# A change to a kernel

A Trainium2 kernel in raw Bass for eight cores. Each change is traced through the code before it is run; then its result is given, and at the end why.

## The inputs

The reference program's inputs, by name, type and shape, before any split over the cores:

~~~text
x: float32 [2, 512, 1024]
ctx_4096: float32 [2, 1024, 1024]
L0_attn_Wq: float32 [1024, 1024]
L0_attn_Wk: float32 [1024, 1024]
L0_attn_Wv: float32 [1024, 1024]
L0_attn_Wo: float32 [1024, 1024]
L0_xattn_x1_scale: float32 [1]
L0_xattn_x1_zp: float32 [1]
L0_xattn_x2_scale: float32 [1]
L0_xattn_x2_zp: float32 [1]
L0_ffn_gate_w: float32 [2752, 1024]
L0_ffn_up_w: float32 [2752, 1024]
L0_ffn_down_w: float32 [1024, 2752]
L0_ffn_gate_a: float32 [16, 1024]
L0_ffn_gate_b: float32 [2752, 16]
L0_ffn_up_a: float32 [16, 1024]
L0_ffn_up_b: float32 [2752, 16]
L0_ffn_down_a: float32 [16, 2752]
L0_ffn_down_b: float32 [1024, 16]
~~~

## The kernel

This version passes the check below. Parts that the changes do not touch are left out, as marked.

~~~python
import numpy as np
import concourse.bass as bass
from concourse import mybir
F32 = mybir.dt.float32
F32R = mybir.dt.float32r
BF16 = mybir.dt.bfloat16
FP16 = mybir.dt.float16
ALU = mybir.AluOpType
ACT = mybir.ActivationFunctionType
AX = mybir.AxisListType
NCORES = 8
P = 128
BATCH, SEQ, D = 2, 512, 1024
NK = D // P
KC = SEQ // P
NH, HD = 32, 32
HG = P // HD
NG = NH // HG
HALF = 512
HH = HALF // HD
FH = 2752
NM = (FH + P - 1) // P
RANK = 16
R3 = 96
EPS = 1e-5
SM_SCALE = np.float32(1.0) / np.sqrt(np.float32(HD))
P_SCALE = 8192.0
ROUND = float(1.5 * 2 ** 23)
QMID, QMAX = 128.0, 255.0
KCH = 4
NB = (FH + HALF - 1) // HALF
LASTW = FH - (NB - 1) * HALF
DW = D + RANK
DCOL = ((0, 346, 346), (346, 348, 348), (694, 346, 330))
LAST_BANKS = (2, 0, 1)
TURN_T2, FIRST_LORA = 9, 3
SLOT = 2 * DW
PROJ = [(kind, h, i) for kind, h in (("v", 0), ("q", 0), ("v", 1), ("q", 1), ("k", 0), ("k", 1)) for i in range(2)]
K0 = 8
O0 = len(PROJ)
NATT = O0 + 4
def _ffn_chunks():
# ... lines 43 to 60 left out
FFN, GATE, UP, DOWN = _ffn_chunks()
NCH = NATT + len(FFN)
NW = 5
BASE_RAW = 5
EXT_RAW = 8
LOW = ["G" if c < 2 or O0 <= c < NATT else "V" for c in range(NCH)]
RAW_CYCLE = ["e4", "b1", "e0", "e1", "e2", "e3", "b2", "b3", "e5", "e6", "e7", "b4", "b0"]
def raw_slot(c):
    return f"b{c % BASE_RAW}" if c < NATT else RAW_CYCLE[(c - NATT) % len(RAW_CYCLE)]
RAW_USERS = {}
for _c in range(NCH):
    RAW_USERS.setdefault(raw_slot(_c), []).append(_c)
def low_count(c):
    return sum(e == LOW[c] for e in LOW[:c + 1])
QUARTERS = 4
SCORE_LAG, TURN_LAG, AV_LAG = 7, 9, 10
SUM_LAG, NORM_LAG = 14, 15
HIGH_SLOT = {O0 - 1: 2, O0: 16, O0 + 1: 20, O0 + 2: 24, O0 + 3: 28, O0 + 4: 36, O0 + 5: 40}
OUT_SLOT = [32, 33, 34, 35, 38, 39, 42, 45]
RESIDUAL_SLOT = [36, 37]
KEY_SLOTS = QUARTERS * NG
NSLOT = OUT_SLOT[-1] + 1
WARM = (140, 20, 65)
def at_slot(i, lag):
    n = (i - lag) // HG
    return n if (i - lag) % HG == 0 and 0 <= n < NG else None
def scored(i):
    first = i - SCORE_LAG
    return (first, first + 1) if first % 2 == 0 and 0 <= first < NH else ()
def loaded_count(c):
    users = RAW_USERS[raw_slot(c)]
    return sum(32 if K0 <= n < O0 else 16 for n in users[:users.index(c) + 1])
UNITS = [(0, 0), (0, 1), (1, 0), (1, 1), (0, 2), (0, 3), (1, 2), (1, 3)]
UNITS += [(c, t) for c in range(2, NCH) if not K0 <= c < O0 for t in range(KC if c in (4, 5) else 1)]
def used_count(c, t=None):
    return max(i for i, unit in enumerate(UNITS) if unit[0] == c and t in (None, unit[1])) + 1
def project_count(kind, h, t):
    return used_count(PROJ.index((kind, h, 1)), t)
def wait(eng, sem, count):
    if count > 0:
        eng.wait_ge(sem, count)
class Memory:
    def __init__(self, nc, start):
        self.nc, self.top = nc, start
    def new(self, name, shape, dt):
        size = int(np.prod(shape[1:])) * (2 if dt in (BF16, FP16) else 4)
        at = self.top
        self.top += -(-size // 32) * 32
        return self.nc.alloc_sbuf_tensor_at(name, shape, dt, offset=at), at
    def over(self, at, name, shape, dt):
        return self.nc.alloc_sbuf_tensor_at(name, shape, dt, offset=at)
def build_program(nc):
    x_in = nc.dram_tensor("x", (KC, P, D), F32, kind="ExternalInput").ap()
    ctx_in = nc.dram_tensor("ctx", (NK, P, D), F32, kind="ExternalInput").ap()
    tab_in = nc.dram_tensor("tab", (P, P + 2 * HD + 2 * KC * HD), F32, kind="ExternalInput").ap()
    quant_in = nc.dram_tensor("quant", (4,), F32, kind="ExternalInput").ap()
    watt = nc.dram_tensor("watt", (NATT, P, KCH, HALF), F32, kind="ExternalInput").ap()
    wgu = nc.dram_tensor("wgu", (2 * 2 * (NB - 1), P, KCH, HALF), F32, kind="ExternalInput").ap()
    wgl = nc.dram_tensor("wgl", (2, P, KCH, 2 * LASTW), F32, kind="ExternalInput").ap()
    wdown = nc.dram_tensor("wdown", (NM, P, DW), F32, kind="ExternalInput").ap()
    gu_a = nc.dram_tensor("gu_a", (P, NK, R3), F32, kind="ExternalInput").ap()
    gu_b = nc.dram_tensor("gu_b", (R3, 2, FH), F32, kind="ExternalInput").ap()
    down_b = nc.dram_tensor("down_b", (R3, D), F32, kind="ExternalInput").ap()
    out = nc.dram_tensor("out", (P, D), F32, kind="ExternalOutput").ap()
    mem = Memory(nc, 1152)
    xT_hi, at_region = mem.new("xT_hi", [P, NK, SEQ], F32R)
    xT_lo, _ = mem.new("xT_lo", [P, NK, SEQ], F32R)
# ... lines 128 to 130 left out
    kT_hi, _ = mem.new("kT_hi", [P, 2, SEQ], F32R)
    kT_lo, _ = mem.new("kT_lo", [P, 2, SEQ], F32R)
    vp[1], at_v1 = mem.new("vp1", [P, KC, HH, 3 * HD], BF16)
    NCR = 3
# ... lines 135 to 140 left out
    for i in range(BASE_RAW):
        one, at = mem.new(f"base_raw{i}", [P, SLOT], F32)
        base_raw.append(one)
        base_lo.append(mem.over(at, f"base_lo{i}", [P, SLOT], F32R))
    w_hi, _ = mem.new("w_hi", [P, NW, SLOT], F32R)
    q2, at_q2 = mem.new("q2", [P, NK, D], BF16)
    gb_st = [mem.over(at_q2 + 8 * HALF * i, f"gb_st{i}", [R3, 2, HALF], F32R) for i in range(2)]
# ... lines 148 to 153 left out
    NPT = 3
    pT_hi, at_pT = mem.new("pT_hi", [P, NPT, KC * P], FP16)
    pT_lo, _ = mem.new("pT_lo", [P, NPT, KC * P], FP16)
    NPROB = 3
    prob, _ = mem.new("prob", [P, NPROB, SEQ], F32)
    c_raw = [mem.over(at_pT + 4 * D * i, f"c_raw{i}", [P, D], F32) for i in range(NCR)]
    assert 4 * D * NCR <= 4 * NPT * KC * P + 4 * NPROB * SEQ
    xtile = [mem.over(at_v1 + 4 * D * t if t < 3 else at_keys, f"xtile{t}", [P, D], F32) for t in range(KC)]
    assert 4 * D * 3 <= 2 * KC * HH * 3 * HD and 4 * D <= 8 * SEQ
    a_raw = mem.over(at_pT, "a_raw", [P, NK, R3], F32)
# ... lines 164 to 168 left out
    gb_raw = [mem.over(at_rope + 8 * HALF * i, f"gb_raw{i}", [R3, 2, HALF], F32) for i in range(2)]
    xres, _ = mem.new("xres", [P, D], F32)
    attn, at_attn = mem.new("attn", [P, D], F32)
    xn = mem.over(at_attn, "xn", [P, D], F32)
# ... lines 173 to 177 left out
    NHT = HALF // P
    hT_hi = mem.over(at_aT, "hT_hi", [P, 2, NHT, P], F32R)
    hT_lo = mem.over(at_aT_lo, "hT_lo", [P, 2, NHT, P], F32R)
    colsum, _ = mem.new("colsum", [P, D], F32)
# ... lines 182 to 184 left out
    tab, _ = mem.new("tab_sb", [P, P + 2 * HD + 2 * KC * HD], F32)
    ident_b, _ = mem.new("ident_b", [P, P], BF16)
    ones, _ = mem.new("ones", [P, P], BF16)
    t2, _ = mem.new("t2", [P, R3], F32)
    t2_st, _ = mem.new("t2_st", [R3, P], F32R)
    scal, _ = mem.new("scal", [P, 13], F32)
    stats, _ = mem.new("stats", [P, KC + 2, 2, 6], F32)
    mv, _ = mem.new("mv", [P, KC + 2, 2], F32)
    var, _ = mem.new("var", [P, KC + 2], F32)
    dev, _ = mem.new("dev", [P, KC + 2], F32)
    rstd, _ = mem.new("rstd", [P, KC + 2], F32)
    newt, _ = mem.new("newt", [P, KC + 2], F32)
    neg_max, _ = mem.new("neg_max", [P, NH], F32)
    sums, _ = mem.new("sums", [P, NH], F32)
    rinv, _ = mem.new("rinv", [P, NH], F32)
    warm, _ = mem.new("warm", [P, 2], F32)
    eps, _ = mem.new("eps", [P, 1], F32)
    unround, _ = mem.new("unround", [P, 1], F32)
    shift, _ = mem.new("shift", [P, KC + 2], F32)
    ident = tab[:, 0:P]
    cos_q, sin_q = tab[:, P:P + HD], tab[:, P + HD:P + 2 * HD]
    cos_sin_k = tab[:, P + 2 * HD:].rearrange("p (s t d) -> p s t d", s=2, d=HD)
    swap = [(d + HD // 2) % HD for d in range(HD)]
    S1, Z1, S2, Z2, R1, R2, D1, D2, S12, S12D1, KDD, CSC, CBI = (scal[:, i:i + 1] for i in range(13))
    bank = [nc.alloc_psum_tensor(f"bank{i}", [P, HALF], F32) for i in range(8)]
    def raw(c):
        s = raw_slot(c)
        return (base_raw if s[0] == "b" else ext_raw)[int(s[1:])]
    def low(c):
        s = raw_slot(c)
        return (base_lo if s[0] == "b" else ext_lo)[int(s[1:])]
    def high_count(c):
        return (w_hi_made, c) if c else (first_hi_made, 1)
    def chunk_done(c):
        return (keys_made, 2 * (c - K0) + 2) if K0 <= c < O0 else (used, used_count(c))
    def width(c):
        if c < NATT:
            return KCH * HALF
        kind, b, _ = FFN[c - NATT]
        return {"g": KCH * HALF, "u": KCH * HALF, "gu": KCH * 2 * LASTW}.get(kind, 2 * DW)
    def chunk_source(c):
        if c < NATT:
            return watt[c]
        kind, b, i = FFN[c - NATT]
        if kind in "gu" and kind != "gu":
            return wgu[4 * b + 2 * (kind == "u") + i]
        return wgl[i] if kind == "gu" else None
    sem = nc.alloc_semaphore
    x_loaded = [[sem(f"x_loaded{t}_{h}") for h in range(2)] for t in range(KC)]
    tab_loaded, quant_loaded = sem("tab_loaded"), sem("quant_loaded")
    c_loaded = [sem(f"c_loaded{i}") for i in range(NCR)]
    raw_loaded = {s: sem(f"raw_loaded_{s}") for s in RAW_USERS}
    a_loaded, db_loaded = sem("a_loaded"), sem("db_loaded")
    gb_loaded = [sem(f"gb_loaded{i}") for i in range(2)]
    stored = sem("stored")
    first_hi_made, w_hi_made, used = sem("first_hi_made"), sem("w_hi_made"), sem("used")
    low_made = {"V": sem("low_made_vector"), "G": sem("low_made_pool")}
    dve_seq, const_made, eps_made, scal_made = (sem(n) for n in ("dve_seq", "const_made", "eps_made", "scal_made"))
    ln_var, ln_dev, ln_rstd = sem("ln_var"), sem("ln_dev"), sem("ln_rstd")
    ln_x = [sem("ln_x_by_vector"), sem("ln_x_by_scalar")]
    x_turned, x_hi_made, x_lo_made = sem("x_turned"), sem("x_hi_made"), sem("x_lo_made")
    rope_ab, rope_c = sem("rope_ab"), sem("rope_c")
    angles_made, angles_turned, rope_k_made, keys_made, k_swapped, k_sin, k_cos, k_sum, k_hi, k_lo = (sem(n) for n in (
        "angles_made", "angles_turned", "rope_k_made", "keys_made", "k_swapped", "k_sin", "k_cos", "k_sum", "k_hi", "k_lo"))
    rope_turned, rope_hi, rope_lo = sem("rope_turned"), sem("rope_hi"), sem("rope_lo")
    v1_made, v_rest, v2_made, v3_made = (sem(n) for n in ("v1_made", "v_rest", "v2_made", "v3_made"))
    c_scaled, c_rounded, c_coded = sem("c_scaled"), sem("c_rounded"), sem("c_coded")
    score_done, max_made, exp_done = sem("score_done"), sem("max_made"), sem("exp_done")
    p_turned, p_hi_made, p_lo_made, av_done = (sem(n) for n in ("p_turned", "p_hi_made", "p_lo_made", "av_done"))
# ... lines 254 to 266 left out
    X_BANK = [(6, 7), (4, 5)]
    Q_BANK = [4, 7]
    S_BANK = [4, 5]
    O_BANK = 7
    Y_BANK = [0, 1]
    P_BANK = [6, 2]
    A_BANK = 3
    C_BANK = [2, 3]
    D_BANK = [5, 6, 7]
    L_BANK = [5, 6, 0]
    H_BANK = 4
    def p_bank(i):
        return P_BANK[i % 2]
    def gate_bank(b):
        return 2 * (b % 2)
    def up_bank(b):
        return 2 * (b % 2) + (b < NB - 1)
    def block_width(b):
        return HALF if b < NB - 1 else LASTW
    block = nc.Block()
    with block:
        @block.sync
        def _(sp):
            def load_chunk(c):
                s = raw_slot(c)
                n = RAW_USERS[s].index(c)
                if n > 0:
                    sp.wait_ge(*chunk_done(RAW_USERS[s][n - 1]))
                elif s[0] == "e":
                    i = int(s[1:])
                    if i <= 3:
                        sp.wait_ge(keys_made, NG)
                    if i in (3, 4):
                        sp.wait_ge(av_done, HH)
                    elif i == 5:
                        sp.wait_ge(score_done, NH)
                        sp.wait_ge(av_done, HH)
                    elif i > 5:
                        sp.wait_ge(av_done, NH)
                src = chunk_source(c)
                if K0 <= c < O0:
                    pair = c - K0
                    at = slice(2 * P * (pair % 2), 2 * P * (pair % 2 + 1))
                    for i in range(2):
                        sp.dma_start(raw(c)[:, 8 * P * i:8 * P * (i + 1)].rearrange("p (k c) -> p k c", k=KCH),
                                     watt[K0 + 2 * (pair // 2) + i][:, :, at]).then_inc(raw_loaded[s], 16)
                elif src is not None:
                    sp.dma_start(raw(c)[:, 0:width(c)], src.rearrange("p k c -> p (k c)")).then_inc(raw_loaded[s], 16)
                else:
                    _, b, i = FFN[c - NATT]
                    m = NHT * b + 2 * i
                    sp.dma_start(raw(c)[:, :].rearrange("p (m c) -> p m c", m=2),
                                 wdown[m:m + 2].rearrange("m p c -> p m c")).then_inc(raw_loaded[s], 16)
            def load_context(i):
                wait(sp, c_coded, i - NCR + 1)
                sp.dma_start(c_raw[i % NCR][:, :], ctx_in[i]).then_inc(c_loaded[i % NCR], 16)
            def load_gu_b(b):
                n = block_width(b)
                if b < 2:
                    sp.wait_ge(rope_turned, 2)
                else:
                    sp.wait_ge(gb_lo, b - 1)
                sp.dma_start(gb_raw[b % 2][:, :, 0:n], gu_b[:, :, b * HALF:b * HALF + n]).then_inc(gb_loaded[b % 2], 16)
            for t in range(KC):
                for h in range(2):
                    cols = slice(h * HALF, (h + 1) * HALF)
                    sp.dma_start((xtile[t] if t else xres)[:, cols], x_in[t][:, cols]).then_inc(x_loaded[t][h], 16)
                if t == 1:
                    sp.dma_start(tab[:, :], tab_in).then_inc(tab_loaded, 16)
                    load_chunk(0)
                    load_chunk(1)
            load_chunk(2)
            sp.dma_start(scal[:, 0:4], quant_in.partition_broadcast(P)).then_inc(quant_loaded, 16)
            load_chunk(3)
            for i in range(NCR):
                load_context(i)
            for c in range(4, 9):
                load_chunk(c)
            load_context(NCR)
# ... lines 346 to 351 left out
            load_gu_b(1)
            after_attention = NATT + RAW_CYCLE.index("e6")
            for c in range(NATT, NCH):
                if c == after_attention:
                    sp.wait_ge(av_done, NH)
                    sp.dma_start(a_raw[:, :, :], gu_a).then_inc(a_loaded, 16)
                if c == NATT + len(RAW_CYCLE):
                    sp.wait_ge(prod_done, 2)
                    sp.dma_start(db_raw[:, :], down_b).then_inc(db_loaded, 16)
                for b in range(2, NB):
                    if c == min(GATE[b] - 8 + len(RAW_CYCLE), NCH - 1):
                        load_gu_b(b)
                load_chunk(c)
            for i, j in enumerate(LAST_BANKS):
                at, _, n = DCOL[j]
                sp.wait_ge(y_done, i + 1)
                sp.dma_start(out[:, at:at + n], xres[:, at:at + n]).then_inc(stored, 16)
            sp.wait_ge(stored, 16 * len(DCOL))
        @block.tensor
        def _(pe):
            def weights_hi(c):
                pe.wait_ge(*high_count(c))
            def weights_lo(c):
                pe.wait_ge(low_made[LOW[c]], low_count(c))
            def weights(c, n):
                return (w_hi[:, c % NW, 0:KCH * n].rearrange("p (k c) -> p k c", k=KCH),
                        low(c)[:, 0:KCH * n].rearrange("p (k c) -> p k c", k=KCH))
            def product(c, dst, s_hi, s_lo, n, start, stop, parts=(0, 1, 2)):
                hi, lo = weights(c, n)
                for part in parts:
                    s, w = ((s_hi, hi), (s_lo, hi), (s_hi, lo))[part]
                    if part == 2:
                        weights_lo(c)
                    for k in range(KCH):
                        last = pe.matmul(dst, s(k), w[:, k, :], start=(start and part == 0 and k == 0),
                                         stop=(stop and part == 2 and k == KCH - 1))
                return last
            def project(c, t, parts=(0, 1, 2)):
                kind, h, i = PROJ[c]
                dst = bank[Q_BANK[h] if kind == "q" else t][:, :]
                last = product(c, dst, lambda k: xT_hi[:, KCH * i + k, t * P:(t + 1) * P],
                               lambda k: xT_lo[:, KCH * i + k, t * P:(t + 1) * P], HALF, i == 0, i == 1, parts)
                if 2 in parts:
                    last.then_inc(used, 1)
            def turn_x(t):
                for h in range(2):
                    pe.wait_ge(ln_x[t % 2], 2 * (t // 2) + h + 1)
                    wait(pe, x_lo_made, 2 * (t - 2) + h + 1 if t >= 2 else 0)
                    for k in range(KCH):
                        last = pe.transpose(bank[X_BANK[t % 2][h]][:, k * P:(k + 1) * P],
                                            xtile[t][:, (KCH * h + k) * P:(KCH * h + k + 1) * P], ident)
                    last.then_inc(x_turned, 1)
            def project_keys(g, quarter):
                c = K0 + g // 2
                if quarter == 0:
                    weights_hi(c)
                    if g < 2:
                        pe.wait_ge(v_rest, KC + g + 1)
                    else:
                        pe.wait_ge(k_lo, g - 1)
                hi, lo = (w.rearrange("p (k c) -> p k c", k=NK)
                          for w in (w_hi[:, c % NW, 0:KCH * HALF], low(c)[:, 0:KCH * HALF]))
                steps = [(w, x, k) for w, x in ((hi, xT_hi), (hi, xT_lo), (lo, xT_hi)) for k in range(NK)]
                n = len(steps) // QUARTERS
# ... lines 416 to 423 left out
            def turn_angles():
                pe.wait_ge(angles_made, 2)
                for i in range(2):
                    for t in range(KC):
                        last = pe.transpose(bank[5 + i][:, t * P:(t + 1) * P],
                                            angles[:, i, t, :, :].rearrange("p j d -> p (j d)"), ident)
                    last.then_inc(angles_turned, 1)
            def turn_rope(h):
                pe.wait_ge(rope_c, h + 1)
                for g in range(HALF // P):
                    last = pe.transpose(bank[Q_BANK[h]][:, g * P:(g + 1) * P],
                                        rope[:, h, 0, g * P:(g + 1) * P], ident)
                last.then_inc(rope_turned, 1)
            def score(pair):
# ... lines 438 to 442 left out
                for n, (q, k) in enumerate(((qT_hi, kT_hi), (qT_hi, kT_lo), (qT_lo, kT_hi))):
                    for i in pair:
                        rows = slice(HD * (i % HG), HD * (i % HG + 1))
                        last = pe.matmul(bank[S_BANK[i % 2]][:, :], q[rows, g, :], k[rows, g % 2, :],
                                         start=(n == 0), stop=(n == 2))
                        if n == 2:
                            last.then_inc(score_done, 1)
            def turn_prob(i):
                pe.wait_ge(exp_done, i + 1)
                wait(pe, p_lo_made, i - 1)
                if i == 1:
                    pe.wait_ge(v_rest, 2 * KC)
                for c in range(KC):
                    last = pe.transpose(bank[p_bank(i)][:, c * P:(c + 1) * P],
                                        prob[:, i % NPROB, c * P:(c + 1) * P], ident)
                last.then_inc(p_turned, 1)
            def attend(i):
# ... lines 460 to 467 left out
                for c in range(KC):
                    high = (pT_hi, 3 * HD)
                    low = (pT_lo, 2 * HD)
                    for part, n in ((high, low) if c == 0 else (low, high)):
                        last = pe.matmul(dst[:, 0:n], part[:, i % NPT, c * P:(c + 1) * P], vp[i // HH][:, c, i % HH, 0:n],
                                         start=(c == 0 and n == 3 * HD), stop=(c == KC - 1 and n == 3 * HD))
                last.then_inc(av_done, 1)
            def turn_attn(g):
                pe.wait_ge(o_normed, g + 1)
                if g == 0:
                    pe.wait_ge(v_rest, 2 * KC)
                wait(pe, a_lo_made, g)
                pe.transpose(bank[A_BANK][:, 0:P], attn[:, g * P:(g + 1) * P], ident).then_inc(a_turned, 1)
            def output_product(g):
# ... lines 482 to 484 left out
                for h in range(2):
                    c, k = O0 + 2 * (g // KCH) + h, g % KCH
                    if k == 0:
                        weights_hi(c)
                        weights_lo(c)
                    hi, lo = weights(c, HALF)
                    for part, (a, w) in enumerate(((aT_hi, hi), (aT_lo, hi), (aT_hi, lo))):
                        last = pe.matmul(bank[Y_BANK[h]][:, :], a[:, g, :], w[:, k, :], start=(g == 0 and part == 0),
                                         stop=(g == NG - 1 and part == 2))
                    if k == KCH - 1:
                        last.then_inc(used, 1)
            def add_residual(h):
                pe.wait_ge(x_loaded[0][h], 16)
                pe.matmul(bank[Y_BANK[h]][:, :], ident, xres[:, h * HALF:(h + 1) * HALF], start=False, stop=False)
            def column_sums(h, part):
                for k in range(KCH * part, KCH * (part + 1)):
                    last = pe.matmul(bank[S_BANK[h]][:, :], ones[:, :], q2[:, k, h * HALF:(h + 1) * HALF],
                                     start=(k == 0), stop=(k == NK - 1))
                if part == 1:
                    last.then_inc(col_done, 1)
            def keep_warm(n, idle_bank):
                for _ in range(n):
                    pe.matmul(bank[idle_bank][:, 0:P], ones[:, :], ones[:, :], start=True, stop=True)
            pe.wait_ge(const_made, 1)
            keep_warm(WARM[0], 0)
            pe.wait_ge(tab_loaded, 16)
            turn_x(0)
            slot = 0
            turn_x(1)
            for pair in ((0, 1), (2, 3)):
                for c in range(2):
                    for t in pair:
                        pe.wait_ge(x_hi_made, 2 * t + PROJ[c][2] + 1)
                        weights_hi(c)
                        project(c, t, (0,))
                        pe.wait_ge(x_lo_made, 2 * t + PROJ[c][2] + 1)
                        project(c, t, (1,))
                for c in range(2):
                    for t in pair:
                        project(c, t, (2,))
                    if pair[0] == 0:
                        turn_x(2 + c)
            for c in range(2, K0):
                weights_hi(c)
                if PROJ[c][0] == "q":
                    project(c, 0)
# ... lines 531 to 540 left out
            for i in range(NSLOT):
# ... lines 542 to 553 left out
                if i in RESIDUAL_SLOT:
                    add_residual(RESIDUAL_SLOT.index(i))
                if i in OUT_SLOT:
                    output_product(OUT_SLOT.index(i))
                if i == OUT_SLOT[-2] + 1:
                    pe.wait_ge(c_coded, NK)
# ... lines 560 to 563 left out
            column_sums(1, 1)
            keep_warm(WARM[1], 2)
            for h in range(2):
                pe.wait_ge(coded, h + 1)
# ... lines 568 to 571 left out
            for h in range(2):
# ... lines 573 to 582 left out
                last.then_inc(prod_done, 1)
            keep_warm(WARM[2], 7)
            for h in range(2):
                pe.wait_ge(ln_x[0], KC + h + 1)
# ... lines 587 to 590 left out
            def lora_inputs():
                pe.wait_ge(ga_lo, 1)
                pe.wait_ge(x3_lo_made, 2)
                for n, (a, xT) in enumerate(((a_hi, x3T_hi), (a_hi, x3T_lo), (a_lo, x3T_hi))):
                    for k in range(NK):
                        last = pe.matmul(bank[6][0:R3, 0:P], a[:, k, :], xT[:, k, :],
                                         start=(n == 0 and k == 0), stop=(n == 2 and k == NK - 1))
                last.then_inc(t_done, 1)
            def gate_or_up(b, first, dst, n, parts):
                for i in range(2):
                    c = first + i
                    weights_hi(c)
                    for part in range(3):
                        if first == GATE[0] and part < 2:
                            pe.wait_ge((x3_hi_made, x3_lo_made)[part], i + 1)
                        last = product(c, dst[:, 0:n], lambda k: x3T_hi[:, KCH * i + k, :],
                                       lambda k: x3T_lo[:, KCH * i + k, :], n, i == 0, False, (part,))
                    if i == 0:
                        last.then_inc(used, 1)
# ... lines 610 to 621 left out
            def turn_hidden(b):
                pe.wait_ge(hid_made, b + 1)
                wait(pe, h_lo_made, b)
                n = block_width(b)
                for m in range(-(-n // P)):
                    rows = min(P, n - m * P)
                    last = pe.transpose(bank[H_BANK][0:rows, m * P:(m + 1) * P], hid[:, m * P:m * P + rows], ident)
                last.then_inc(h_turned, 1)
            def turn_t2():
                pe.wait_ge(t2_made, 1)
                pe.transpose(bank[H_BANK][0:R3, 0:P], t2[:, :], ident).then_inc(t2_turned, 1)
            def lora_term(j):
                at, _, n = DCOL[j]
                pe.matmul(bank[L_BANK[j]][:, 0:n], t2_st[:, :], db_st[:, at:at + n],
                          start=(j == 2), stop=True).then_inc(lora_done, 1)
# ... lines 637 to 681 left out
        def _(act):
            def split_high(c):
                s = raw_slot(c)
                act.wait_ge(raw_loaded[s], loaded_count(c))
                if c >= NW:
                    act.wait_ge(*chunk_done(c - NW))
                nc.scalar.activation(w_hi[:, c % NW, 0:width(c)], raw(c)[:, 0:width(c)], ACT.Copy).then_inc(w_hi_made, 1)
            def split_quarter(c, j):
                s = raw_slot(c)
                n = width(c) // 4
                if j == 0:
                    act.wait_ge(raw_loaded[s], loaded_count(c))
                    act.wait_ge(*chunk_done(c - NW))
                last = nc.scalar.activation(w_hi[:, c % NW, j * n:(j + 1) * n], raw(c)[:, j * n:(j + 1) * n], ACT.Copy)
                if j == 3:
                    last.then_inc(w_hi_made, 1)
            def root(k, n, m=1):
                act.wait_ge(ln_var, k)
                nc.scalar.activation(dev[:, n:n + m], mv[:, n:n + m, 1], ACT.Sqrt, bias=eps[:, :]).then_inc(ln_dev, 1)
            def normalise(t):
                act.wait_ge(ln_rstd, t // 2 + 1)
                for h in range(2):
                    cols = slice(h * HALF, (h + 1) * HALF)
                    nc.scalar.activation(xtile[t][:, cols], xtile[t][:, cols], ACT.Identity, scale=rstd[:, t:t + 1],
                                         bias=shift[:, t:t + 1]).then_inc(ln_x[1], 1)
            def x_high(t):
                for h in range(2):
                    act.wait_ge(x_turned, 2 * t + h + 1)
                    nc.scalar.activation(xT_hi[:, KCH * h:KCH * (h + 1), t * P:(t + 1) * P],
                                         bank[X_BANK[t % 2][h]][:, :].rearrange("p (k t) -> p k t", k=KCH),
                                         ACT.Copy).then_inc(x_hi_made, 1)
            def rope_high(h):
                act.wait_ge(rope_turned, h + 1)
                nc.scalar.activation(qT_hi[:, KCH * h:KCH * (h + 1), :],
                                     bank[Q_BANK[h]][:, :].rearrange("p (g t) -> p g t", g=KCH),
                                     ACT.Copy).then_inc(rope_hi, 1)
            def keys_high(g):
                act.wait_ge(k_sum, g + 1)
                wait(act, score_done, HG * (g - 1))
                nc.scalar.activation(kT_hi[:, g % 2, :], bank[g % 2][:, :], ACT.Copy).then_inc(k_hi, 1)
            def value_first(v):
                h, t = v // KC, v % KC
                act.wait_ge(used, project_count("v", h, t))
                nc.scalar.activation(vp[h][:, t, :, 0:HD],
                                     bank[t][:, :].rearrange("p (h d) -> p h d", d=HD), ACT.Copy).then_inc(v1_made, 1)
            def context_affine(i):
                act.wait_ge(c_loaded[i % NCR], 16 * (i // NCR + 1))
                nc.scalar.activation(c_raw[i % NCR][:, :], c_raw[i % NCR][:, :], ACT.Relu,
                                     scale=R2, bias=Z2).then_inc(c_scaled, 1)
            def context_code(i):
                act.wait_ge(c_rounded, i + 1)
                nc.scalar.activation(q2[:, i, :], c_raw[i % NCR][:, :], ACT.Identity, bias=unround[:, :]).then_inc(c_coded, 1)
            def exponent(i):
                act.wait_ge(max_made, i + 1)
                wait(act, p_turned, i - NPROB + 1)
                nc.scalar.activation(prob[:, i % NPROB, :], bank[S_BANK[i % 2]][:, :], ACT.Exp, bias=neg_max[:, i:i + 1],
                                     accum_out=sums[:, i:i + 1]).then_inc(exp_done, 1)
            def prob_high(i):
                act.wait_ge(p_turned, i + 1)
                wait(act, av_done, i - NPT + 1)
                nc.scalar.activation(pT_hi[:, i % NPT, :], bank[p_bank(i)][:, :], ACT.Copy,
                                     scale=P_SCALE).then_inc(p_hi_made, 1)
            def attn_high(g):
                act.wait_ge(a_turned, g + 1)
                nc.scalar.activation(aT_hi[:, g, :], bank[A_BANK][:, 0:P], ACT.Copy).then_inc(a_hi_made, 1)
# ... lines 747 to 816 left out
            cols = slice(HALF, D)
            nc.scalar.activation(xn[:, cols], bank[Y_BANK[1]][:, :], ACT.Identity, scale=CSC, bias=CBI).then_inc(code_scaled, 1)
            act.wait_ge(code_turned, 1)
            nc.scalar.activation(q1T[:, 0:KCH, :], bank[6][:, :].bitcast(BF16)[:, 0:HALF].rearrange("p (k t) -> p k t", k=KCH),
# ... lines 821 to 824 left out
            def lora_high(b):
                n = block_width(b)
                act.wait_ge(gb_loaded[b % 2], 16 * (b // 2 + 1))
                if b < 2:
                    act.wait_ge(prod_done, 2)
                else:
                    act.wait_ge(used, used_count(UP[b - 2] + 1))
                nc.scalar.activation(gb_st[b % 2][:, :, 0:n], gb_raw[b % 2][:, :, 0:n], ACT.Copy).then_inc(gb_hi, 1)
# ... lines 833 to 843 left out
            def silu(b):
                act.wait_ge(used, used_count(GATE[b] + 1))
                wait(act, hid_made, b)
                n = block_width(b)
                nc.scalar.activation(sil[:, 0:n], bank[gate_bank(b)][:, 0:n], ACT.Silu).then_inc(sil_made, 1)
            def hidden_high(b):
                act.wait_ge(h_turned, b + 1)
                if b >= 2:
                    act.wait_ge(used, used_count(DOWN[b - 2] + 1))
                n = block_width(b)
                for m in range(0, n, HALF if n == HALF else P):
                    rows, cols = min(P, n - m), HALF if n == HALF else P
                    last = nc.scalar.activation(hT_hi[0:rows, b % 2, :, :].rearrange("p m t -> p (m t)")[:, m:m + cols],
                                                bank[H_BANK][0:rows, m:m + cols], ACT.Copy)
                last.then_inc(h_hi_made, 1)
# ... lines 859 to 881 left out
            def split_low(c):
                if LOW[c] == "G":
                    pool.wait_ge(*high_count(c))
                    n = width(c)
                    nc.gpsimd.tensor_tensor(low(c)[:, 0:n], raw(c)[:, 0:n], w_hi[:, c % NW, 0:n].bitcast(F32),
                                            ALU.subtract).then_inc(low_made["G"], 1)
            def keys_sine(g):
                pool.wait_ge(k_swapped, g + 1)
                if g == 0:
                    pool.wait_ge(rope_k_made, 2)
                nc.gpsimd.tensor_tensor(k_rot[:, g % 2, :], k_rot[:, g % 2, :], rope_k[:, 1, :], ALU.mult).then_inc(k_sin, 1)
            def value_third(v):
                h, t = v // KC, v % KC
                pool.wait_ge(v2_made, v + 1)
                nc.gpsimd.tensor_tensor(vp[h][:, t, :, 2 * HD:3 * HD],
                                        rope[:, v % 4 // 2, v % 2, :].rearrange("p (h d) -> p h d", d=HD),
                                        vp[h][:, t, :, HD:2 * HD], ALU.subtract).then_inc(v3_made, 1)
# ... lines 899 to 907 left out
        def _(dve):
            links = [0]
            def link(ins):
                links[0] += 1
                ins.then_inc(dve_seq, 1)
                dve.wait_ge(dve_seq, links[0])
            def split_low(c):
                if LOW[c] == "V":
                    dve.wait_ge(*high_count(c))
                    n = width(c)
                    nc.vector.tensor_tensor(low(c)[:, 0:n], raw(c)[:, 0:n], w_hi[:, c % NW, 0:n].bitcast(F32),
                                            ALU.subtract).then_inc(low_made["V"], 1)
            def norm_stats(n, src, h):
                return nc.vector.bn_stats(stats[:, n, h, :], src[:, h * HALF:(h + 1) * HALF])
            def norm_root(k, n, m=1):
# ... lines 923 to 938 left out
            def norm_scale(n, m=1):
                return nc.vector.tensor_tensor(rstd[:, n:n + m], rstd[:, n:n + m], newt[:, n:n + m], ALU.mult)
            def normalise(n, dst, src):
                for h in range(2):
                    cols = slice(h * HALF, (h + 1) * HALF)
                    nc.vector.tensor_scalar(dst[:, cols], src[:, cols], mv[:, n, 0:1], rstd[:, n:n + 1],
                                            ALU.subtract, ALU.mult).then_inc(ln_x[0], 1)
            def x_low(t):
                for h in range(2):
                    dve.wait_ge(x_hi_made, 2 * t + h + 1)
                    dst = (slice(None), slice(KCH * h, KCH * (h + 1)), slice(t * P, (t + 1) * P))
                    nc.vector.tensor_tensor(xT_lo[dst], bank[X_BANK[t % 2][h]][:, :].rearrange("p (k t) -> p k t", k=KCH),
                                            xT_hi[dst].bitcast(F32), ALU.subtract).then_inc(x_lo_made, 1)
            def rope_products(h):
# ... lines 953 to 959 left out
                for to, frm in ((0, half), (half, 0)):
                    last = nc.vector.tensor_tensor(b[:, :, to:to + half], src[:, :, frm:frm + half],
                                                   sin_q[:, to:to + half].unsqueeze(1).broadcast_to([P, HH, half]), ALU.mult)
                last.then_inc(rope_ab, 1)
                dve.wait_ge(rope_ab, h + 1)
                nc.vector.tensor_tensor(rope[:, h, 0, :], rope[:, h, 0, :], rope[:, h, 1, :], ALU.add).then_inc(rope_c, 1)
            def rope_low(h):
                dve.wait_ge(rope_hi, h + 1)
                at = slice(KCH * h, KCH * (h + 1))
                nc.vector.tensor_tensor(qT_lo[:, at, :], bank[Q_BANK[h]][:, :].rearrange("p (g t) -> p g t", g=KCH),
                                        qT_hi[:, at, :].bitcast(F32), ALU.subtract).then_inc(rope_lo, 1)
            def keys_swap(g):
                dve.wait_ge(keys_made, g + 1)
                if g == 0:
                    dve.wait_ge(rope_k_made, 2)
                nc.vector.stream_shuffle(k_rot[:, g % 2, :], bank[g % 2][:, :], swap).then_inc(k_swapped, 1)
                dve.wait_ge(k_swapped, g + 1)
                nc.vector.tensor_tensor(bank[g % 2][:, :], bank[g % 2][:, :], rope_k[:, 0, :], ALU.mult).then_inc(k_cos, 1)
            def keys_sum(g):
                dve.wait_ge(k_sin, g + 1)
                dve.wait_ge(k_cos, g + 1)
                nc.vector.tensor_tensor(bank[g % 2][:, :], bank[g % 2][:, :], k_rot[:, g % 2, :], ALU.add).then_inc(k_sum, 1)
            def keys_low(g):
                dve.wait_ge(k_hi, g + 1)
                nc.vector.tensor_tensor(kT_lo[:, g % 2, :], bank[g % 2][:, :], kT_hi[:, g % 2, :].bitcast(F32),
                                        ALU.subtract).then_inc(k_lo, 1)
            def value_parts(v):
                h, t = v // KC, v % KC
                rest = rope[:, v % 4 // 2, v % 2, :].rearrange("p (h d) -> p h d", d=HD)
                dve.wait_ge(v1_made, v + 1)
                wait(dve, v3_made, v - 3)
                if v == KC:
                    dve.wait_ge(rope_turned, 1)
                nc.vector.tensor_tensor(rest, bank[t][:, :].rearrange("p (h d) -> p h d", d=HD), vp[h][:, t, :, 0:HD],
                                        ALU.subtract).then_inc(v_rest, 1)
                dve.wait_ge(v_rest, v + 1)
                nc.vector.tensor_copy(vp[h][:, t, :, HD:2 * HD], rest).then_inc(v2_made, 1)
            def context_round(i):
                dve.wait_ge(c_scaled, i + 1)
                nc.vector.tensor_scalar(c_raw[i % NCR][:, :], c_raw[i % NCR][:, :], QMAX, ROUND,
                                        ALU.min, ALU.add).then_inc(c_rounded, 1)
            def maximum(i):
                dve.wait_ge(score_done, i + 1)
                nc.vector.tensor_reduce(neg_max[:, i:i + 1], bank[S_BANK[i % 2]][:, :], AX.X, ALU.max,
                                        negate=True).then_inc(max_made, 1)
            def prob_low(i):
                dve.wait_ge(p_hi_made, i + 1)
                nc.vector.scalar_tensor_tensor(out=pT_lo[:, i % NPT, :], in0=bank[p_bank(i)][:, :], scalar=P_SCALE,
                                               in1=pT_hi[:, i % NPT, :], op0=ALU.mult, op1=ALU.subtract).then_inc(p_lo_made, 1)
            def attn_sums(g):
                dve.wait_ge(av_done, HG * (g + 1))
                nc.vector.tensor_reduce(attn[:, g * P:(g + 1) * P].rearrange("p (j d) -> p j d", d=HD),
                                        bank[O_BANK][:, 0:3 * P].rearrange("p (j c d) -> p j d c", c=3, d=HD),
                                        AX.X, ALU.add).then_inc(o_summed, 1)
            def attn_norm(g):
                heads = slice(HG * g, HG * (g + 1))
                dve.wait_ge(o_summed, g + 1)
                dve.wait_ge(rinv_made, g + 1)
                dst = attn[:, g * P:(g + 1) * P].rearrange("p (j d) -> p j d", d=HD)
                nc.vector.scalar_tensor_tensor(out=dst, in0=dst, scalar=1.0 / P_SCALE,
                                               in1=rinv[:, heads].unsqueeze(2).broadcast_to([P, HG, HD]),
                                               op0=ALU.mult, op1=ALU.mult).then_inc(o_normed, 1)
            def attention_slot(i):
# ... lines 1023 to 1025 left out
                if group is not None:
                    heads = slice(HG * group, HG * (group + 1))
                    nc.vector.reciprocal(rinv[:, heads], sums[:, heads]).then_inc(rinv_made, 1)
                    attn_sums(group)
# ... lines 1030 to 1039 left out
                if at_slot(i, QUARTERS) is not None:
                    keys_sum(at_slot(i, QUARTERS))
            def attn_low(g):
                dve.wait_ge(a_hi_made, g + 1)
                nc.vector.tensor_tensor(aT_lo[:, g, :], bank[A_BANK][:, 0:P], aT_hi[:, g, :].bitcast(F32),
                                        ALU.subtract).then_inc(a_lo_made, 1)
            nc.vector.memset(warm[:, :], 1.0)
            nc.vector.memset(ones[:, :], 1.0).then_inc(const_made, 1)
            nc.vector.memset(unround[:, :], -(ROUND + QMID))
            nc.vector.memset(eps[:, :], EPS).then_inc(eps_made, 1)
            nc.vector.memset(t2[:, :], 0.0)
            def load_stats(t):
                for h in range(2):
                    dve.wait_ge(x_loaded[t][h], 16)
                    last = norm_stats(t, xtile[t] if t else xres, h)
                link(last)
            def tile_scales(t):
                norm_root(t // 2 + 1, t, 2)
                link(norm_scale(t, 2))
                nc.vector.tensor_tensor(shift[:, t + 1:t + 2], shift[:, t + 1:t + 2], rstd[:, t + 1:t + 2], ALU.mult).then_inc(ln_rstd, 1)
                normalise(t, xtile[t], xtile[t] if t else xres)
            load_stats(0)
            load_stats(1)
            tile_scales(0)
            dve.wait_ge(raw_loaded[raw_slot(0)], 16)
            nc.vector.tensor_copy(w_hi[:, 0, 0:width(0)], raw(0)[:, 0:width(0)]).then_inc(first_hi_made, 1)
            x_low(0)
            x_low(1)
            load_stats(2)
            load_stats(3)
            tile_scales(2)
            split_low(0)
            x_low(2)
            x_low(3)
            dve.wait_ge(quant_loaded, 16)
            nc.vector.reciprocal(R1, S1)
            nc.vector.tensor_tensor(S12, S1, S2, ALU.mult)
            nc.vector.tensor_scalar(D1, Z1, -1.0, QMID, ALU.mult, ALU.add)
# ... lines 1078 to 1119 left out
            for h in range(2):
                dve.wait_ge(used, used_count(O0 + 2 + h))
                ins = nc.vector.bn_stats(stats[:, n2, h, :], bank[Y_BANK[h]][:, :])
            link(ins)
# ... lines 1124 to 1128 left out
            for h in range(2):
                cols = slice(h * HALF, (h + 1) * HALF)
                if h == 0:
                    dve.wait_ge(code_affine, 1)
                    link(nc.vector.tensor_scalar(xn[:, cols], bank[Y_BANK[0]][:, :], CSC, CBI, ALU.mult, ALU.add))
                else:
                    dve.wait_ge(code_scaled, 1)
                link(nc.vector.tensor_scalar(xn[:, cols], xn[:, cols], 0.0, QMAX, ALU.max, ALU.min))
                nc.vector.tensor_scalar(code[:, cols], xn[:, cols], ROUND, ROUND + QMID,
                                        ALU.add, ALU.subtract).then_inc(coded, 1)
            for h in range(2):
                cols = slice(h * HALF, (h + 1) * HALF)
                dve.wait_ge(col_made, h + 1)
                if h == 1:
                    dve.wait_ge(code_turned, 2)
                    nc.vector.tensor_copy(q1T[:, KCH:NK, :],
                                          bank[7][:, :].bitcast(BF16)[:, 0:HALF].rearrange("p (k t) -> p k t", k=KCH)
                                          ).then_inc(q1_out[1], 1)
                ins = nc.vector.scalar_tensor_tensor(out=xres[:, cols], in0=colsum[:, cols], scalar=S12D1, in1=bank[Y_BANK[h]][:, :],
                                                     op0=ALU.mult, op1=ALU.add)
            link(ins)
            split_low(NATT + 2)
            for h in range(2):
                cols = slice(h * HALF, (h + 1) * HALF)
                dve.wait_ge(prod_done, h + 1)
                link(nc.vector.scalar_tensor_tensor(out=xres[:, cols], in0=bank[C_BANK[h]][:, :], scalar=S12, in1=xres[:, cols],
                                                    op0=ALU.mult, op1=ALU.add))
                ins = norm_stats(n3, xres, h)
            link(ins)
            norm_root(4, n3)
# ... lines 1159 to 1171 left out
            def lora_low(b):
                n = block_width(b)
                dve.wait_ge(gb_hi, b + 1)
                rows = slice(0, 32)
                nc.vector.tensor_tensor(gb_st[b % 2][rows, :, 0:n], gb_raw[b % 2][rows, :, 0:n],
                                        gb_st[b % 2][rows, :, 0:n].bitcast(F32), ALU.subtract).then_inc(gb_lo, 1)
# ... lines 1178 to 1187 left out
            def hidden(b):
                dve.wait_ge(sil_made, b + 1)
                dve.wait_ge(used, used_count(UP[b] + 1))
                wait(dve, h_turned, b)
                n = block_width(b)
                at = 0 if b < NB - 1 else n
                nc.vector.tensor_tensor(hid[:, 0:n], sil[:, 0:n], bank[up_bank(b)][:, at:at + n], ALU.mult).then_inc(hid_made, 1)
            def hidden_low(b):
                dve.wait_ge(h_hi_made, b + 1)
                n = block_width(b)
                for m in range(0, n, HALF if n == HALF else P):
                    rows, cols = min(P, n - m), HALF if n == HALF else P
                    hi = hT_hi[0:rows, b % 2, :, :].rearrange("p m t -> p (m t)")[:, m:m + cols]
                    lo = hT_lo[0:rows, b % 2, :, :].rearrange("p m t -> p (m t)")[:, m:m + cols]
                    last = nc.vector.tensor_tensor(lo, bank[H_BANK][0:rows, m:m + cols], hi.bitcast(F32), ALU.subtract)
                last.then_inc(h_lo_made, 1)
# ... lines 1204 to 1220 left out
            at, _, n = DCOL[2]
            nc.vector.tensor_tensor(xres[:, at:at + n], xres[:, at:at + n], bank[D_BANK[2]][:, 0:n], ALU.add).then_inc(y_added, 1)
            dve.wait_ge(t2_hi, 1)
            nc.vector.tensor_tensor(t2_st[64:R3, :], bank[H_BANK][64:R3, 0:P], t2_st[64:R3, :].bitcast(F32), ALU.subtract).then_inc(t2_lo, 1)
            dve.wait_ge(y_added, 1)
            for i, j in enumerate(LAST_BANKS):
                at, _, n = DCOL[j]
                dve.wait_ge(lora_done, i + 1)
                nc.vector.tensor_tensor(xres[:, at:at + n], xres[:, at:at + n], bank[L_BANK[j]][:, 0:n], ALU.add).then_inc(y_done, 1)
def _arrange(inputs):
    a = {k: np.asarray(v) for k, v in inputs.items()}
    def halves(w):
        w = w.reshape(2, KCH, P, 2, HALF).transpose(3, 0, 2, 1, 4)
        return w.reshape(4, P, KCH, HALF)
# ... lines 1235 to 1238 left out
    def blocks(w):
        wt = w.T.reshape(2, KCH, P, FH).transpose(0, 2, 1, 3)
        full = wt[..., :(NB - 1) * HALF].reshape(2, P, KCH, NB - 1, HALF).transpose(3, 0, 1, 2, 4)
        return full, wt[..., (NB - 1) * HALF:]
# ... lines 1243 to 1250 left out
    def three(w, at):
        z = np.zeros((3, 32, w.shape[1]), w.dtype)
        z[:, at:at + RANK] = w
        return z.reshape(R3, -1)
# ... lines 1255 to 1272 left out
def kernel(**inputs):
    import concourse.bacc as bacc
    from concourse.bass_utils import run_bass_kernel_spmd
    nc = bacc.Bacc("TRN2", target_bir_lowering=False, num_devices=NCORES, dynamic_dma_scratch_size=1024)
    build_program(nc)
    r = run_bass_kernel_spmd(nc, _arrange(inputs), core_ids=list(range(NCORES)))
    tiles = np.stack([r.results[core]["out"] for core in range(NCORES)])
    return tiles.reshape(BATCH, SEQ, D)
~~~

## The check

Each version is built for the chip and then run in the instruction-level simulator with its race detector on. The run must end, and the outputs must be finite and agree with the reference within bounds. A version can fail by a data race, a semaphore race, a deadlock, NaN or inf, wrong values, a read of memory that it has not written, or a refusal by the build. The simulator fills memory that was never written with NaN and refuses most reads of bytes that still belong to an earlier tile.

## Change 1, to the kernel above

~~~diff
--- before.py
+++ after.py
@@ -80,7 +80,7 @@
 RESIDUAL_SLOT = [36, 37]
 KEY_SLOTS = QUARTERS * NG
 NSLOT = OUT_SLOT[-1] + 1
-WARM = (140, 20, 65)
+WARM = (110, 20, 65)
 def at_slot(i, lag):
     n = (i - lag) // HG
     return n if (i - lag) % HG == 0 and 0 <= n < NG else None
@@ -89,7 +89,7 @@
     return (first, first + 1) if first % 2 == 0 and 0 <= first < NH else ()
 def loaded_count(c):
     users = RAW_USERS[raw_slot(c)]
-    return sum(32 if K0 <= n < O0 else 16 for n in users[:users.index(c) + 1])
+    return sum(32 if K0 <= n < O0 or n == 0 else 16 for n in users[:users.index(c) + 1])
 UNITS = [(0, 0), (0, 1), (1, 0), (1, 1), (0, 2), (0, 3), (1, 2), (1, 3)]
 UNITS += [(c, t) for c in range(2, NCH) if not K0 <= c < O0 for t in range(KC if c in (4, 5) else 1)]
 def used_count(c, t=None):
@@ -214,7 +214,7 @@
         s = raw_slot(c)
         return (base_lo if s[0] == "b" else ext_lo)[int(s[1:])]
     def high_count(c):
-        return (w_hi_made, c) if c else (first_hi_made, 1)
+        return (w_hi_made, c) if c else (first_hi_made, 2)
     def chunk_done(c):
         return (keys_made, 2 * (c - K0) + 2) if K0 <= c < O0 else (used, used_count(c))
     def width(c):
@@ -230,7 +230,7 @@
             return wgu[4 * b + 2 * (kind == "u") + i]
         return wgl[i] if kind == "gu" else None
     sem = nc.alloc_semaphore
-    x_loaded = [[sem(f"x_loaded{t}_{h}") for h in range(2)] for t in range(KC)]
+    x_loaded = [sem(f"x_loaded{t}") for t in range(KC)]
     tab_loaded, quant_loaded = sem("tab_loaded"), sem("quant_loaded")
     c_loaded = [sem(f"c_loaded{i}") for i in range(NCR)]
     raw_loaded = {s: sem(f"raw_loaded_{s}") for s in RAW_USERS}
@@ -304,7 +304,11 @@
                     elif i > 5:
                         sp.wait_ge(av_done, NH)
                 src = chunk_source(c)
-                if K0 <= c < O0:
+                if c == 0:
+                    for i in range(2):
+                        at = slice(KCH * HALF // 2 * i, KCH * HALF // 2 * (i + 1))
+                        sp.dma_start(raw(c)[:, at], src.rearrange("p k c -> p (k c)")[:, at]).then_inc(raw_loaded[s], 16)
+                elif K0 <= c < O0:
                     pair = c - K0
                     at = slice(2 * P * (pair % 2), 2 * P * (pair % 2 + 1))
                     for i in range(2):
@@ -328,9 +332,7 @@
                     sp.wait_ge(gb_lo, b - 1)
                 sp.dma_start(gb_raw[b % 2][:, :, 0:n], gu_b[:, :, b * HALF:b * HALF + n]).then_inc(gb_loaded[b % 2], 16)
             for t in range(KC):
-                for h in range(2):
-                    cols = slice(h * HALF, (h + 1) * HALF)
-                    sp.dma_start((xtile[t] if t else xres)[:, cols], x_in[t][:, cols]).then_inc(x_loaded[t][h], 16)
+                sp.dma_start((xtile[t] if t else xres)[:, :], x_in[t]).then_inc(x_loaded[t], 16)
                 if t == 1:
                     sp.dma_start(tab[:, :], tab_in).then_inc(tab_loaded, 16)
                     load_chunk(0)
@@ -383,6 +385,8 @@
                     if part == 2:
                         weights_lo(c)
                     for k in range(KCH):
+                        if (c, part, k) == (0, 0, KCH // 2):
+                            weights_hi(c)
                         last = pe.matmul(dst, s(k), w[:, k, :], start=(start and part == 0 and k == 0),
                                          stop=(stop and part == 2 and k == KCH - 1))
                 return last
@@ -494,7 +498,7 @@
                     if k == KCH - 1:
                         last.then_inc(used, 1)
             def add_residual(h):
-                pe.wait_ge(x_loaded[0][h], 16)
+                pe.wait_ge(x_loaded[0], 16)
                 pe.matmul(bank[Y_BANK[h]][:, :], ident, xres[:, h * HALF:(h + 1) * HALF], start=False, stop=False)
             def column_sums(h, part):
                 for k in range(KCH * part, KCH * (part + 1)):
@@ -515,7 +519,10 @@
                 for c in range(2):
                     for t in pair:
                         pe.wait_ge(x_hi_made, 2 * t + PROJ[c][2] + 1)
-                        weights_hi(c)
+                        if c == 0:
+                            pe.wait_ge(first_hi_made, 1)
+                        else:
+                            weights_hi(c)
                         project(c, t, (0,))
                         pe.wait_ge(x_lo_made, 2 * t + PROJ[c][2] + 1)
                         project(c, t, (1,))
@@ -1049,8 +1056,8 @@
             nc.vector.memset(eps[:, :], EPS).then_inc(eps_made, 1)
             nc.vector.memset(t2[:, :], 0.0)
             def load_stats(t):
+                dve.wait_ge(x_loaded[t], 16)
                 for h in range(2):
-                    dve.wait_ge(x_loaded[t][h], 16)
                     last = norm_stats(t, xtile[t] if t else xres, h)
                 link(last)
             def tile_scales(t):
@@ -1061,8 +1068,10 @@
             load_stats(0)
             load_stats(1)
             tile_scales(0)
-            dve.wait_ge(raw_loaded[raw_slot(0)], 16)
-            nc.vector.tensor_copy(w_hi[:, 0, 0:width(0)], raw(0)[:, 0:width(0)]).then_inc(first_hi_made, 1)
+            for i in range(2):
+                at = slice(width(0) // 2 * i, width(0) // 2 * (i + 1))
+                dve.wait_ge(raw_loaded[raw_slot(0)], 16 * (i + 1))
+                nc.vector.tensor_copy(w_hi[:, 0, at], raw(0)[:, at]).then_inc(first_hi_made, 1)
             x_low(0)
             x_low(1)
             load_stats(2)
~~~

### Trace

1. The diff, hunk by hunk.
   - `WARM[0]` goes from 140 to 110: idle matmuls into bank 0.
   - `loaded_count` charges 32 for chunk 0 instead of 16: semaphore `raw_loaded_b0`.
   - `high_count(0)` becomes `(first_hi_made, 2)`.
   - `x_loaded` becomes one semaphore per tile instead of one per half.
   - `load_chunk(0)` issues two DMAs into halves of `base_raw0`, both on `raw_loaded_b0`.
   - The x load becomes one DMA per tile.
   - `product` waits again at `(c, part, k) == (0, 0, 2)`.
   - `add_residual` waits on `x_loaded[0]`.
   - The first projection loop waits `first_hi_made` at 1 for chunk 0.
   - `load_stats` waits once per tile.
   - The Vector copy of chunk 0 into `w_hi[:, 0]` becomes two copies, with waits at 16 and 32.

2. `keep_warm(WARM[0], 0)`. Does the shorter run remove an ordering? Each idle matmul reads `ones` after `const_made`, writes bank 0 with `start=True, stop=True`, and increments nothing. The real work follows on the same queue behind `pe.wait_ge(tab_loaded, 16)`. Only time changes.

3. `loaded_count`. `raw_slot(c)` is `b{c % 5}` below NATT = 16, so `b0` is used by 0, 5, 10, 15 and later by FFN chunks. Increments: 32 for chunk 0, 16 for 5, 32 for 10 (a key chunk, two DMAs), 16 for 15. The function gives 32, 48, 80 and 96, which equals the running sums. With the old 16 for chunk 0, the wait of chunk 5 would have passed too early, and the new term is what prevents that. Other slots do not contain 0 and keep their counts.

4. `high_count(0)`. The Vector copies increment `first_hi_made` twice, once each, so 2 is reachable. `split_low(0)` waits for 2 through `high_count` before overwriting `raw(0)` with `low(0)`, which shares its bytes. Both copies have then completed, so neither reads overwritten data.

5. The x load. `x_loaded[t]` has one DMA and one increment of 16, and `load_stats(t)` waits for 16 before either half's `norm_stats`. For t = 0 the destination is `xres`, 1024 columns, full width. `add_residual(h)` waits on the same semaphore. The printed users have all dropped the `[h]` index. `normalise` reads the tile later on the same engine, behind that wait and the `link`. This closes.

6. Tensor engine on chunk 0. `weights(0, 512)` views 2048 columns as k = 0..3 of 512. The first copy covers columns 0..1023, which is k = 0 and 1. The loop waits `first_hi_made` at 1, and k = 2 then meets `weights_hi(0)`, which waits for 2 before columns 1024..2047 are read. First trip t = 0: k 0, 1 after value 1, then k 2, 3 after value 2. At t = 1 and for the second pair the waits are already met. Parts 1 and 2 come later on the same queue. Is the value 1 unambiguous? Both increments come from Vector copies, and the Trainium skill gives the Vector queue as strict FIFO, so the first copy supplies the 1. No deadlock is seen either: the Vector copies wait only on DMAs.

7. Space and shapes. `base_raw0` has SLOT = 2080 columns; the halves are 0:1024 and 1024:2048. The source halves are the same slices of a `(P, 2048)` view. The SBUF copies keep the operand types of the single copy, F32 in and F32R out, and no tensor grows.

8. The loads of chunk 0 themselves. On the sync queue:
   `for i in range(2):` ... `sp.dma_start(raw(c)[:, at], ...).then_inc(raw_loaded[s], 16)`
   No wait stands between the two. `RAW_USERS["b0"].index(0)` is 0 and the slot is not an `e` slot, so no wait precedes them either. Both are in flight together and both count on `raw_loaded_b0`, from 0 to 32.

9. The reader. `dve.wait_ge(raw_loaded[raw_slot(0)], 16 * (i + 1))` waits for 16 at i = 0, then copies `raw(0)[:, 0:1024]`. Which increments can make the 16? The Trainium skill states that a DMA's 16 comes from up to 16 engines finishing independently, and that completion is not FIFO per issuing queue. With 128 partitions each transfer uses 16 engines. Ten increments from half 0 and six from half 1 reach 16 while six engines of half 0 still have data to land. The skill names this very shape: two DMAs in flight sharing one semaphore, with a wait for the first one's count passing early and partitions read stale.

10. Does something else order the first half before that wait? The Vector engine has already waited on `x_loaded[0]` and `x_loaded[1]` in `load_stats`. Those are other DMAs, issued before chunk 0, and say nothing about it. `tile_scales(0)` waits on norm semaphores and `dve_seq` only. The wait at 16 is therefore the sole guard of the first copy.

11. Comparison with the key chunks. Chunks 8 to 11 also put two DMAs on one semaphore, but `split_high` and `split_quarter` wait for `loaded_count`, which includes the full 32, so no intermediate value is consulted. The count 32 for half 1 here is likewise sound. Only the 16 is a partial count over two unordered increments. The earlier x loads used one semaphore per half and never depended on a partial count.

12. Weighing. Counts after chunk 0, the `first_hi_made` thresholds, the x semaphores and the shapes hold. The left-out lines (`project_keys`, `norm_root` and others) do not bear on the wait at 16. The fault is that wait, which can be met by increments of either DMA. It also leaves the copy of columns 0..1023 unordered with the first DMA's write, but the ambiguity lies in the semaphore, and it is present whatever the schedule shows. NaN or wrong values would need an unlucky completion order. The forecast is a semaphore race on `raw_loaded_b0`, with a data race on `base_raw0` as the second possibility.

Verdict before the run: it fails with a semaphore race (chance of passing: 7 in 100).

### Result

The version failed with a semaphore race.

~~~text
SemaphoreRace: DVE (I-3360) waits for semaphore $109 raw_loaded_b0 >= 16, which can be met by SP (I-148) (incremented it to 16) and also by SP (I-149) (incremented it to 32): on hardware the wait may pass after either.
~~~

## Trying a fix

Step 9 found this fault: the DVE wait `raw_loaded_b0 >= 16` can be met by SP I-148 or by SP I-149, the two half loads. Each half needs its own semaphore, so chunk 0 adds only 16 to `raw_loaded_b0`. No other printed wait repeats the slip.

~~~diff
--- before.py
+++ after.py
@@ -90,5 +90,5 @@
 def loaded_count(c):
     users = RAW_USERS[raw_slot(c)]
-    return sum(32 if K0 <= n < O0 or n == 0 else 16 for n in users[:users.index(c) + 1])
+    return sum(32 if K0 <= n < O0 else 16 for n in users[:users.index(c) + 1])
 UNITS = [(0, 0), (0, 1), (1, 0), (1, 1), (0, 2), (0, 3), (1, 2), (1, 3)]
 UNITS += [(c, t) for c in range(2, NCH) if not K0 <= c < O0 for t in range(KC if c in (4, 5) else 1)]
@@ -233,4 +233,5 @@
     x_loaded = [sem(f"x_loaded{t}") for t in range(KC)]
     tab_loaded, quant_loaded = sem("tab_loaded"), sem("quant_loaded")
+    first_half_loaded = sem("first_half_loaded")
     c_loaded = [sem(f"c_loaded{i}") for i in range(NCR)]
     raw_loaded = {s: sem(f"raw_loaded_{s}") for s in RAW_USERS}
@@ -308,5 +309,6 @@
                     for i in range(2):
                         at = slice(KCH * HALF // 2 * i, KCH * HALF // 2 * (i + 1))
-                        sp.dma_start(raw(c)[:, at], src.rearrange("p k c -> p (k c)")[:, at]).then_inc(raw_loaded[s], 16)
+                        sp.dma_start(raw(c)[:, at], src.rearrange("p k c -> p (k c)")[:, at]).then_inc(
+                            raw_loaded[s] if i else first_half_loaded, 16)
                 elif K0 <= c < O0:
                     pair = c - K0
@@ -1071,5 +1073,5 @@
             for i in range(2):
                 at = slice(width(0) // 2 * i, width(0) // 2 * (i + 1))
-                dve.wait_ge(raw_loaded[raw_slot(0)], 16 * (i + 1))
+                dve.wait_ge(raw_loaded[raw_slot(0)] if i else first_half_loaded, 16)
                 nc.vector.tensor_copy(w_hi[:, 0, at], raw(0)[:, at]).then_inc(first_hi_made, 1)
             x_low(0)
~~~

Each wait at 16 now has one load that can meet it, and Vector waits for both loads before `first_hi_made` reaches 2. Slot `b0` counts 16, 32, 64, 80 for chunks 0, 5, 10, 15, matching `loaded_count`. The load of chunk 5 stays behind `chunk_done(0)`. One semaphore is added where the x loads gave up four. The remaining risk is a left-out line that indexes `x_loaded` by half or a fault hidden behind this one; both seem small. Chance of passing: 91 in 100.

The patched version passed the check.

The run confirms that one semaphore for each half load removes the reported race and that nothing hidden behind it fails the check; the patched version was not run on a chip. The patch cures the fault and adds no wait, so the early start on columns 0 to 1023 stays. Only the new term of `loaded_count` is taken back. No other printed place needs mending. `WARM` and the merged x loads were not tested alone.

## Why change 1 failed

The deciding rule is in the Trainium skill: a DMA's 16 is a sum over engines that finish independently, so two DMAs in flight on one semaphore can fill a count together. Before the change chunk 0 was one DMA, whose full 16 on `raw_loaded_b0` guarded the whole copy.

A chip would be exposed too: the first `tensor_copy` could read columns 0 to 1023 before they land. Not run.

The trace in hindsight. The forecast before the first run was right, for the right cause. Steps 8 to 10 decided it and hold. Recounted: 32, 48, 80, 96 in step 3, halves 0:1024 and 1024:2048, and k = 2 as the first block in the second half all hold. One sentence of step 5 is too wide: on the Vector engine `normalise` reads only tiles 0 and 2, while tiles 1 and 3 are normalised by the Scalar engine's function of that name, behind `act.wait_ge(ln_rstd, t // 2 + 1)`. The Vector engine raises `ln_rstd` after its wait on `x_loaded`, so the step's conclusion holds. The possible data race in step 12 has the same root, and the patched version does not have it. Its pass, with `first_hi_made` left alone, settles the thresholds 1 and 2 for the check. Step 10's sentence that `tile_scales(0)` waits on norm semaphores and `dve_seq` only rests on `norm_root`, whose body is left out; the reported race agrees with it.

To carry over. When one load is split into several DMAs so that a reader can start early, check that each part awaited separately has its own semaphore, or that the later DMA is ordered after the wait or after the full count of the earlier one. On a shared semaphore without such an order, only the total of all DMAs in flight is a safe count.
